# A change to a kernel

A Trainium2 kernel in Tile for eight cores. Each change is traced through the code before it is run; then its result is given, and at the end why.

## The reference

~~~python
import numpy as np
import jax
import jax.numpy as jnp
def _softmax(x, axis=-1):
    return jax.nn.softmax(x, axis=axis)
def _gelu(x):
    return jax.nn.gelu(x, approximate=True)
def _silu(x):
    return jax.nn.silu(x)
def _sigmoid(x):
    return jax.nn.sigmoid(x)
def _layernorm(x, axis=-1, eps=1e-05):
    m = jnp.mean(x, axis=axis, keepdims=True)
    v = jnp.var(x, axis=axis, keepdims=True)
    return (x - m) / jnp.sqrt(v + eps)
def _scatter_add(tgt, idx, src, axis=0):
    return tgt.at[idx].add(src)
def _segment_sum(src, seg, n):
    return jax.ops.segment_sum(src, seg, n)
kernel_name = 'mk_xattn_ffn_d1_seqx_r4_fa3e8d'
def setup_float32(seed: int=0):
    np.random.seed(seed)
    _w = jnp.asarray
    def _rec_inputs():
        import jax
        import jax.numpy as jnp
        _rk = jax.random.key(0)
        x = -0.0002928 + 1 * jax.random.normal(jax.random.fold_in(_rk, 1), (8, 256, 512), jnp.float32)
        _lenS = 256 - jax.random.randint(jax.random.fold_in(_rk, 7), (8,), 0, max(1, 256 // 4) + 1, jnp.int32)
        _lenS2 = 256 - jax.random.randint(jax.random.fold_in(_rk, 8), (8,), 0, max(1, 256 // 4) + 1, jnp.int32)
        fside_S2_0 = -0.00337071 + 1.01897 * jax.random.normal(jax.random.fold_in(_rk, 11), (256,), jnp.float32)
        _ctx_2048P = jax.random.normal(jax.random.fold_in(_rk, 12), (8, 16, 512), jnp.float32)
        _ctx_2048c = jax.random.dirichlet(jax.random.fold_in(_rk, 512), 0.3 * jnp.ones((16,), jnp.float32), (8, 256))
        _ctx_2048t = jnp.einsum('bsk,bkd->bsd', _ctx_2048c, _ctx_2048P)
        _ctx_2048t = _ctx_2048t * jax.lax.rsqrt(jnp.mean(jnp.square(_ctx_2048t)) + 1e-12) * 0.953939
        ctx_2048 = 0.000675642 + 1.00031 * (_ctx_2048t + 0.3 * jax.random.normal(jax.random.fold_in(_rk, 612), (8, 256, 512), jnp.float32))
        return (x, fside_S2_0, ctx_2048)
    x, fside_S2_0, ctx_2048 = _rec_inputs()
    def _L0_xattn_setup():
        import jax, jax.numpy as jnp
        import numpy as np
        key = jax.random.key(0)
        ks = jax.random.split(key, 5)
        B, D, L, NH = (2, 256, 512, 8)
        H = D // NH
        return {'v': jax.random.normal(ks[0], (B, D, L), jnp.float32), 'k': jax.random.normal(ks[1], (H, L), jnp.float32) * 0.1, 'bias': jax.random.normal(ks[2], (D,), jnp.float32), 'x1': jax.random.normal(ks[3], (B, D, L), jnp.float32), 'x2': jax.random.normal(ks[4], (B, D, L), jnp.float32), 'num_heads': NH}
    _L0_xattn_all = _L0_xattn_setup()
    _L0_xattn_in = {k: v for k, v in _L0_xattn_all.items() if k in ('k',)}
    del _L0_xattn_all
    def _L0_ffn_setup():
        import jax, jax.numpy as jnp
        import numpy as np
        HIDDEN = 512
        N_EXPERTS = 8
        N_SHARED = 2
        TOP_K = 2
        MOE_FF = 352
        SHARED_FF = N_SHARED * MOE_FF
        SCALE = 2.5
        BATCH, SEQ = (2, 256)
        key = jax.random.key(0)
        ks = jax.random.split(key, 8)
        s = 0.02
        return {'hidden_states': jax.random.normal(ks[0], (BATCH, SEQ, HIDDEN), jnp.float32), 'gate_w': jax.random.normal(ks[1], (N_EXPERTS, HIDDEN), jnp.float32) * s, 'shared_wg': jax.random.normal(ks[2], (SHARED_FF, HIDDEN), jnp.float32) * s, 'shared_wu': jax.random.normal(ks[3], (SHARED_FF, HIDDEN), jnp.float32) * s, 'shared_wd': jax.random.normal(ks[4], (HIDDEN, SHARED_FF), jnp.float32) * s, 'exp_wg': jax.random.normal(ks[5], (N_EXPERTS, MOE_FF, HIDDEN), jnp.float32) * s, 'exp_wu': jax.random.normal(ks[6], (N_EXPERTS, MOE_FF, HIDDEN), jnp.float32) * s, 'exp_wd': jax.random.normal(ks[7], (N_EXPERTS, HIDDEN, MOE_FF), jnp.float32) * s}
    _L0_ffn_all = _L0_ffn_setup()
    _L0_ffn_in = {k: v for k, v in _L0_ffn_all.items() if k in ('gate_w', 'shared_wg', 'shared_wu', 'shared_wd', 'exp_wg', 'exp_wu', 'exp_wd')}
    del _L0_ffn_all
    return {'x': x, 'fside_S2_0': fside_S2_0, 'ctx_2048': ctx_2048, 'L0_xattn_k': _L0_xattn_in['k'], 'L0_ffn_gate_w': _L0_ffn_in['gate_w'], 'L0_ffn_shared_wg': _L0_ffn_in['shared_wg'], 'L0_ffn_shared_wu': _L0_ffn_in['shared_wu'], 'L0_ffn_shared_wd': _L0_ffn_in['shared_wd'], 'L0_ffn_exp_wg': _L0_ffn_in['exp_wg'], 'L0_ffn_exp_wu': _L0_ffn_in['exp_wu'], 'L0_ffn_exp_wd': _L0_ffn_in['exp_wd']}
def reference_float32(x, fside_S2_0, ctx_2048, L0_xattn_k, L0_ffn_gate_w, L0_ffn_shared_wg, L0_ffn_shared_wu, L0_ffn_shared_wd, L0_ffn_exp_wg, L0_ffn_exp_wu, L0_ffn_exp_wd):
    import jax
    import jax.numpy as jnp
    def _L0_xattn_ref(v, k, bias, x1, x2, num_heads):
        import jax, jax.numpy as jnp
        import numpy as np
        B, D, L = v.shape
        H = D // num_heads
        fft_size = 2 * L
        vr = v.reshape(B, H, num_heads, L)
        x1r = x1.reshape(B, H, num_heads, L)
        x2r = x2.reshape(B, H, num_heads, L)
        kv = vr[:, :, :, None, :] * x2r[:, :, None, :, :]
        k_f = jnp.fft.rfft(k.astype(jnp.float32), n=fft_size)
        y = jnp.fft.irfft(jnp.fft.rfft(kv, n=fft_size) * k_f[None, :, None, None, :], n=fft_size)[..., :L]
        skip = bias.astype(jnp.float32).reshape(H, num_heads)[None, :, :, None, None]
        y = y + kv * skip
        out = jnp.einsum('bhijl,bhil->bhjl', y, x1r)
        return out.reshape(B, D, L)
    def _L0_ffn_ref(hidden_states, gate_w, shared_wg, shared_wu, shared_wd, exp_wg, exp_wu, exp_wd):
        import jax, jax.numpy as jnp
        import numpy as np
        HIDDEN = 512
        N_EXPERTS = 8
        N_SHARED = 2
        TOP_K = 2
        MOE_FF = 352
        SHARED_FF = N_SHARED * MOE_FF
        SCALE = 2.5
        BATCH, SEQ = (2, 256)
        B, S, D = hidden_states.shape
        T = B * S
        xf = hidden_states.reshape(T, D)
        scores = jax.nn.sigmoid(xf @ gate_w.T)
        topk_w, topk_idx = jax.lax.top_k(scores, TOP_K)
        topk_w = topk_w / (topk_w.sum(axis=-1, keepdims=True) + 1e-20)
        topk_w = topk_w * SCALE
        shared_out = jax.nn.silu(xf @ shared_wg.T) * (xf @ shared_wu.T) @ shared_wd.T
        h = jax.nn.silu(jnp.einsum('td,efd->etf', xf, exp_wg)) * jnp.einsum('td,efd->etf', xf, exp_wu)
        all_out = jnp.einsum('etf,edf->etd', h, exp_wd)
        picked = all_out[topk_idx, jnp.arange(T)[:, None]]
        routed_out = (topk_w[..., None] * picked).sum(axis=1)
        return (shared_out + routed_out).reshape(B, S, D)
    x = x + _L0_xattn_ref(_layernorm(x, axis=-1), L0_xattn_k, fside_S2_0, ctx_2048, ctx_2048, 8)
    x = x + _L0_ffn_ref(_layernorm(x, axis=-1), L0_ffn_gate_w, L0_ffn_shared_wg, L0_ffn_shared_wu, L0_ffn_shared_wd, L0_ffn_exp_wg, L0_ffn_exp_wu, L0_ffn_exp_wd)
    return x
_drawn_inputs = setup_float32
def setup_float32(seed=0):
    import zlib
    import numpy as np
    out = dict(_drawn_inputs(seed))
    spreads = {}
    factors = {'L0_ffn_gate_w': 5.244,
     'L0_ffn_shared_wg': 5.792,
     'L0_ffn_shared_wu': 5.672,
     'L0_ffn_shared_wd': 5.672,
     'L0_ffn_exp_wg': 4.618,
     'L0_ffn_exp_wu': 4.499,
     'L0_ffn_exp_wd': 4.514}
    for name, (base, spread) in spreads.items():
        noise = np.random.default_rng([zlib.crc32(name.encode()), seed]).standard_normal(out[name].shape)
        drawn = base * np.exp(spread * noise) if base else spread * noise
        out[name] = jnp.asarray(drawn.astype(out[name].dtype))
    for name, factor in factors.items():
        out[name] = (out[name] * factor).astype(out[name].dtype)
    return out
def setup_inputs():
    return {k: jnp.asarray(v).astype(jnp.bfloat16) for k, v in setup_float32(0).items()}
def reference(**inputs):
    out = reference_float32(**{k: v.astype(jnp.float32) for k, v in inputs.items()})
    return jax.tree.map(lambda v: v.astype(jnp.bfloat16), out)
~~~

## The kernel

This version passes the check below.

~~~python
from concourse import bass, mybir
from concourse.replica_groups import get_cc_xor_peer_info
AX = ("core_a", "core_b", "hbm")
F32, F32R, F16, BF, I32 = mybir.dt.float32, mybir.dt.float32r, mybir.dt.float16, mybir.dt.bfloat16, mybir.dt.int32
ALU = mybir.AluOpType
ACT = mybir.ActivationFunctionType
NE, FF, SF, D = 8, 352, 704, 512
SC = 64
def input_shard_spec():
    return {
        "x": (None, AX, None),
        "ctx_2048": (None, AX, None),
        "L0_xattn_k": (AX, None),
        "fside_S2_0": (AX,),
    }
def kernel(tc, ins, outs):
    nc = tc.nc
    x, ctx, k, skip = ins["x"], ins["ctx_2048"], ins["L0_xattn_k"], ins["fside_S2_0"]
    gw = ins["L0_ffn_gate_w"]
    out = outs[0]
    V, S, P, T = nc.vector, nc.scalar, nc.gpsimd, nc.tensor
    with tc.sbuf_pool(name="const", bufs=1) as cp, tc.sbuf_pool(name="wts", bufs=1) as wp, \
            tc.sbuf_pool(name="act", bufs=1) as ap, tc.sbuf_pool(name="work", bufs=2) as wk, \
            tc.psum_pool(name="ps", bufs=2) as psp:
        def bank(shape, dt, name, tag):
            return psp.tile(shape, dt, name=name, tag=tag, bufs={"mi": 2, "yy": 4, "ac": 2}[tag])
        x_sb = cp.tile([128, 2, 512], BF, name="x_sb")
        c_sb = cp.tile([128, 2, 512], BF, name="c_sb")
        TT = cp.tile([128, 4, 512], BF, name="TT")
        sk = cp.tile([16, 2], BF, name="sk")
        E16 = cp.tile([16, 128], BF, name="E16")
        skf = cp.tile([128, 2], F32, name="skf")
        gwn = cp.tile([8, 512], BF, name="gwn")
        kpad = cp.tile([4, 640], BF, name="kpad")
        tl = cp.tile([128, 1], F32, name="tl")
        def tok_src(t, tt):
            return bass.AP(t, tt * 16 * 512, [[512, 16], [32 * 512, 8], [1, 512]])
        V.memset(kpad[:, 0:128], 0.0)
        V.memset(tl[:], 0.0)
        kp = kpad[:]
        wgT = wp.tile([128, 4, NE * FF], BF, name="wgT")
        wuT = wp.tile([128, 4, NE * FF], BF, name="wuT")
        wdT = wp.tile([128, 3, NE, D], BF, name="wdT")
        sgT = wp.tile([128, 4, SF], BF, name="sgT")
        suT = wp.tile([128, 4, SF], BF, name="suT")
        sdT = wp.tile([128, 6, D], BF, name="sdT")
        wg, wu, wd = ins["L0_ffn_exp_wg"], ins["L0_ffn_exp_wu"], ins["L0_ffn_exp_wd"]
        order = tc.manual_schedule(engines={mybir.EngineType.SP, mybir.EngineType.Activation, mybir.EngineType.PE,
                                            mybir.EngineType.DVE, mybir.EngineType.Pool})
        order.__enter__()
        nc.sync.dma_start(out=x_sb[:, 0, :], in_=tok_src(x, 0))
        S.dma_start(out=kpad[:, 128:640], in_=k[:, :])
        nc.sync.dma_start(out=c_sb[:, 0, :], in_=tok_src(ctx, 0))
        S.dma_start(out=x_sb[:, 1, :], in_=tok_src(x, 1))
        S.dma_start(out=c_sb[:, 1, :], in_=tok_src(ctx, 1))
        S.activation(out=tl[:], in_=tl[:], func=ACT.Silu)
        S.dma_start(out=sk[:], in_=bass.AP(skip, 0, [[1, 16], [16, 2]]))
        S.dma_start(out=gwn[:], in_=gw[:, :])
        for h in range(4):
            nc.sync.dma_start(out=TT[:, h, :], in_=bass.AP(kp.tensor, kpad[h : h + 1, 128:129].offset, [[kp.ap[0][0], 1], [-1, 128], [1, 512]]))
        nc.sync.dma_start_transpose(out=sgT[:], in_=ins["L0_ffn_shared_wg"][:, :])
        nc.sync.dma_start_transpose(out=suT[:], in_=ins["L0_ffn_shared_wu"][:, :])
        nc.sync.dma_start_transpose(out=sdT[:, 0:5, :], in_=ins["L0_ffn_shared_wd"][:, 0:640])
        nc.sync.dma_start_transpose(out=sdT[:, 5:6, :], in_=ins["L0_ffn_shared_wd"][:, 576:704])
        for e in range(0, NE, 2):
            for o, i in ((wgT, wg), (wuT, wu)):
                nc.sync.dma_start_transpose(out=o[:, :, e * FF : (e + 2) * FF], in_=i[e : e + 2].rearrange("e f d -> (e f) d"))
        for e in range(0, NE, 4):
            nc.sync.dma_start_transpose(out=wdT[:, 0:2, e : e + 4, :].rearrange("p b e d -> p b (e d)"), in_=wd[e : e + 4, :, 0:256].rearrange("e d f -> (e d) f"))
            nc.sync.dma_start_transpose(out=wdT[:, 2:3, e : e + 4, :].rearrange("p b e d -> p b (e d)"), in_=wd[e : e + 4, :, 224:352].rearrange("e d f -> (e d) f"))
        warm = cp.tile([128, 512], BF, name="warm")
        ones = cp.tile([128, 128], F32, name="ones")
        oneb = cp.tile([128, 128], BF, name="oneb")
        idf = cp.tile([128, 128], F32, name="idf")
        idb = cp.tile([128, 128], BF, name="idb")
        idh = cp.tile([128, 128], F16, name="idh")
        idr = cp.tile([128, 128], F32R, name="idr")
        ut = cp.tile([128, 128], BF, name="ut")
        ET = cp.tile([16, 128], BF, name="ET")
        iota = cp.tile([128, 128], F16, name="iota")
        ebase = cp.tile([128, 8], F32, name="ebase")
        eps = cp.tile([128, 1], F32, name="eps")
        mhalf = cp.tile([128, 1], F32, name="mhalf")
        V.memset(warm[:], 0.0)
        V.memset(ones[:], 1.0)
        V.memset(eps[:], 1e-5)
        V.memset(mhalf[:], -0.5)
        V.memset(ebase[:], 2.718281828459045)
        P.affine_select(out=idf[:], in_=ones[:], pattern=[[-1, 128]], compare_op=ALU.is_equal, fill=0.0, base=0, channel_multiplier=1)
        P.affine_select(out=ET[:], in_=ones[0:16, :], pattern=[[-8, 2], [0, 8], [-1, 8]], compare_op=ALU.is_equal, fill=0.0, base=0, channel_multiplier=1)
        P.affine_select(out=E16[:], in_=ones[0:16, :], pattern=[[-1, 16], [0, 8]], compare_op=ALU.is_equal, fill=0.0, base=0, channel_multiplier=1)
        V.tensor_copy(idh[:], idf[:])
        V.tensor_copy(idb[:], idf[:])
        P.tensor_copy(idr[:], idf[:])
        wps = bank([128, 512], F32, "wps", "mi")
        for i in range(9):
            T.matmul(wps[:], lhsT=warm[:, 0:128], rhs=warm[:], start=True, stop=True)
        at_open = tc.sbuf_pool(name="att", bufs=2)
        at = at_open.__enter__()
        G = cp.tile([128, 2, 128], F32R, name="G")
        gwT = cp.tile([128, 4, 8], BF, name="gwT")
        xT = ap.tile([128, 4, 256], F16, name="xT")
        cT = ap.tile([128, 4, 256], F16, name="cT")
        x1 = ap.tile([128, 2, 512], F32, name="x1")
        xlT = ap.tile([128, 4, 256], F16, name="xlT")
        xn = ap.tile([128, 2, 512], F16, name="xn")
        xnT = ap.tile([128, 4, 256], F16, name="xnT")
        def ln_stats(src, nm):
            st = wk.tile([128, 6], F32, name="st")
            mv = wk.tile([128, 2], F32, name="mv" + nm)
            rs = wk.tile([128, 1], F32, name="rs" + nm)
            V.bn_stats(out=st[:], in_=src)
            V.bn_aggr(out=mv[:], in_=st[:])
            P.tensor_tensor(rs[:], mv[:, 1:2], eps[:], ALU.add)
            P.tensor_tensor(rs[:], rs[:], mhalf[:], ALU.pow)
            return mv, rs
        vt, st1 = {}, {}
        accs = [bank([128, 512], F32, f"acc{t}", "ac") for t in range(2)]
        def turn_ctx(tt):
            tq = bank([128, 4, 128], BF, "tpc", "mi")
            for lc in range(4):
                T.transpose(tq[:, lc, :], c_sb[:, tt, lc * 128 : (lc + 1) * 128], idb[:])
            S.copy(cT[:, :, tt * 128 : (tt + 1) * 128], tq[:])
        def norm(tt):
            mv, rs = st1[tt]
            v = at.tile([128, 512], F16, name="v")
            V.tensor_scalar(out=v[:], in0=x_sb[:, tt, :], scalar1=mv[:, 0:1], scalar2=rs[:], op0=ALU.subtract, op1=ALU.mult)
            vt[tt] = v
        def turn_val(tt):
            v = vt[tt]
            tp = bank([128, 4, 128], F16, "tpv", "mi")
            for lc in range(4):
                T.transpose(tp[:, lc, :], v[:, lc * 128 : (lc + 1) * 128], idh[:])
            (S.copy if tt else V.tensor_copy)(xT[:, :, tt * 128 : (tt + 1) * 128], tp[:])
        sks = {}
        def skip_sum():
            skp = bank([128, 2], F32, "skp", "mi")
            T.matmul(skp[:], lhsT=E16[:], rhs=sk[:], start=True, stop=True)
            S.copy(skf[:], skp[:])
            gps = bank([128, 128], F32, "gps", "mi")
            T.matmul(gps[:], lhsT=ET[:], rhs=ET[:], start=True, stop=True)
            for tt in range(2):
                S.activation(out=G[:, tt, :], in_=gps[:], func=ACT.Copy, scale=skf[:, tt : tt + 1])
        def skip_prod(tt):
            pr = at.tile([128, 512], F32R, name="pr")
            P.tensor_tensor(pr[:], vt[tt][:], c_sb[:, tt, :], ALU.mult)
            sks[tt] = pr
        def skip_term(tt):
            sps = bank([128, 512], F32, "sps", "mi")
            T.matmul(sps[:], lhsT=G[:, tt, :], rhs=sks[tt][:], start=True, stop=True)
            ss = at.tile([128, 512], F32, name="ss")
            S.copy(ss[:], sps[:])
            sm = at.tile([128, 512], F32R, name="sm")
            P.tensor_tensor(sm[:], ss[:], c_sb[:, tt, :], ALU.mult)
            sks[tt] = sm
        def add_skip(tt):
            T.matmul(accs[tt][:], lhsT=idr[:], rhs=sks[tt][:], start=False, stop=False, skip_group_check=True)
        kvs, zs = {}, {}
        def make_kv(pr2, lc, second=V):
            for hh, eng in enumerate((V, second)):
                t0 = pr2 * 128 + hh * 64
                t = at.tile([128, 8, 8, 8], F16, name=f"kv{lc}_{hh}")
                eng.tensor_tensor(
                    t[:],
                    xT[:, lc, t0 : t0 + 64].rearrange("p (i b) -> p i b", b=8).unsqueeze(2).to_broadcast([128, 8, 8, 8]),
                    cT[:, lc, t0 : t0 + 64].rearrange("p (j b) -> p j b", b=8).unsqueeze(1).to_broadcast([128, 8, 8, 8]),
                    ALU.mult)
                kvs[pr2, lc, hh] = t
        def conv(pr2, a, share=False):
            z = at.tile([128, 8, 2, 64], F16, name="z", bufs=3)
            zs[pr2, a] = z
            for hh in range(2):
                t0 = pr2 * 128 + hh * 64
                y = bank([128, 512], F32, "y", "yy")
                for m in range(a + 1):
                    dl = a - m
                    T.matmul(y[:], lhsT=TT[:, 2 * pr2 + hh, dl * 128 : (dl + 1) * 128],
                             rhs=kvs[pr2, m, hh][:].rearrange("p i j b -> p (i j b)"), start=(m == 0), stop=(m == a))
                cb = cT[:, a, t0 : t0 + 64].rearrange("p (i b) -> p i b", b=8).unsqueeze(2).to_broadcast([128, 8, 8, 8])
                eng = V
                if share and hh:
                    ys = at.tile([128, 512], F32, name="ys")
                    S.copy(ys[:], y[:])
                    y, eng = ys, P
                eng.tensor_tensor(z[:, :, hh, :].rearrange("p i (j b) -> p i j b", b=8), y[:].rearrange("p (i j b) -> p i j b", i=8, j=8), cb, ALU.mult)
        def start_acc(tt):
            T.matmul(accs[tt][:], lhsT=idb[:], rhs=x_sb[:, tt, :], start=True, stop=False, skip_group_check=True)
        def fold(pr2, a):
            for i in range(8):
                T.matmul(accs[pr2][:, a * 128 : (a + 1) * 128], lhsT=zs[pr2, a][:, i].rearrange("p h t -> p (h t)"), rhs=idh[:],
                         start=False, stop=(i == 7 and a == 3), skip_group_check=True)
        def router_consts():
            gtp = bank([128, 4, 8], BF, "gtp", "mi")
            for dc in range(4):
                T.transpose(gtp[:, dc, :], gwn[:, dc * 128 : (dc + 1) * 128], idb[0:8, 0:8])
            S.copy(gwT[:], gtp[:])
            V.memset(oneb[:], 1.0)
            P.affine_select(out=ut[:], in_=ones[:], pattern=[[1, 128]], compare_op=ALU.is_gt, fill=0.0, base=0, channel_multiplier=-1)
            P.iota(iota[:], pattern=[[1, 128]], base=-1000, channel_multiplier=0, allow_small_or_imprecise_dtypes=True)
        mask = ap.tile([128, 2, 8], BF, name="mask")
        wn = ap.tile([128, 2, 8], F16, name="wn")
        posm = ap.tile([128, 2, 8], F16, name="posm")
        sel = ap.tile([128, 2, NE, SC], F16, name="sel")
        selw = ap.tile([128, 2, NE, SC], F16, name="selw")
        selT = ap.tile([128, 4, 2, 128], F16, name="selT")
        xg = ap.tile([128, 4, 4, 4, SC], F16, name="xg")
        hh = ap.tile([128, NE, 3, 2 * SC], BF, name="hh")
        R = {}
        def router_stats(tt):
            R["st", tt] = ln_stats(accs[tt][:], "2")
            S.copy(x1[:, tt, :], accs[tt][:])
        def router_norm(tt):
            mv, rs = R["st", tt]
            t32 = wk.tile([128, 512], F32, name="t32")
            xl = wk.tile([128, 512], F16, name="xl")
            V.tensor_scalar(out=xn[:, tt, :], in0=x1[:, tt, :], scalar1=mv[:, 0:1], scalar2=rs[:], op0=ALU.subtract, op1=ALU.mult)
            V.tensor_scalar(out=t32[:], in0=x1[:, tt, :], scalar1=mv[:, 0:1], scalar2=rs[:], op0=ALU.subtract, op1=ALU.mult)
            V.tensor_tensor(xl[:], t32[:], xn[:, tt, :], ALU.subtract)
            R["xl", tt] = xl
        def router_turn(tt, low):
            src = R["xl", tt] if low else xn[:, tt, :]
            tp = bank([128, 4, 128], F16, "tpm", "mi")
            for dc in range(4):
                T.transpose(tp[:, dc, :], src[:, dc * 128 : (dc + 1) * 128], idh[:])
            S.copy((xlT if low else xnT)[:, :, tt * 128 : (tt + 1) * 128], tp[:])
        def router_top(tt):
            ts = slice(tt * 128, (tt + 1) * 128)
            lg = bank([128, 8], F32, "lg", "mi")
            for n, w in enumerate((xnT, xlT)):
                for dc in range(4):
                    T.matmul(lg[:], lhsT=w[:, dc, ts], rhs=gwT[:, dc, :], start=(n == 0 and dc == 0), stop=(n == 1 and dc == 3))
            lgs = wk.tile([128, 8], F32, name="lgs")
            sg = wk.tile([128, 8], F32, name="sgm")
            m8 = wk.tile([128, 8], F32, name="m8")
            V.max(out=m8[:], in_=lg[:])
            V.tensor_scalar(out=mask[:, tt, :], in0=lg[:], scalar1=m8[:, 1:2], scalar2=None, op0=ALU.is_ge)
            S.copy(lgs[:], lg[:])
            R["top", tt] = lgs, sg, m8
        def router_exp(tt):
            lgs, sg, _ = R["top", tt]
            V.tensor_scalar(out=sg[:], in0=lgs[:], scalar1=-1.0, scalar2=80.0, op0=ALU.mult, op1=ALU.min)
            P.tensor_tensor(sg[:], ebase[:], sg[:], ALU.pow)
        def router_slots(tt):
            pos = bank([128, 8], F32, "pos", "mi")
            T.matmul(pos[:], lhsT=ut[:], rhs=mask[:, tt, :], start=True, stop=True)
            V.scalar_tensor_tensor(out=posm[:, tt, :], in0=mask[:, tt, :], scalar=-1000.0, in1=pos[:], op0=ALU.mult, op1=ALU.add)
            for dst, src in ORD[tt]:
                n = len(range(8)[src])
                V.tensor_tensor(sel[:, tt, dst, :], iota[:, 0:SC].unsqueeze(1).to_broadcast([128, n, SC]),
                                posm[:, tt, src].unsqueeze(2).to_broadcast([128, n, SC]), ALU.is_equal)
        def router_weights(tt):
            lgs, sg, m8 = R["top", tt]
            mk = wk.tile([128, 8], F32, name="mk")
            ssum = wk.tile([128, 1], F32, name="ssum")
            V.tensor_scalar(out=sg[:], in0=sg[:], scalar1=1.0, scalar2=None, op0=ALU.add)
            V.reciprocal(sg[:], sg[:])
            V.scalar_tensor_tensor(out=mk[:], in0=lgs[:], scalar=m8[:, 1:2], in1=sg[:], op0=ALU.is_ge, op1=ALU.mult, accum_out=ssum[:])
            V.tensor_scalar(out=ssum[:], in0=ssum[:], scalar1=1e-20, scalar2=None, op0=ALU.add)
            V.reciprocal(ssum[:], ssum[:])
            V.tensor_scalar(out=wn[:, tt, :], in0=mk[:], scalar1=ssum[:], scalar2=2.5, op0=ALU.mult, op1=ALU.mult)
            for dst, src in ORD[tt]:
                n = len(range(8)[src])
                P.tensor_tensor(selw[:, tt, dst, :], sel[:, tt, dst, :], wn[:, tt, src].unsqueeze(2).to_broadcast([128, n, SC]), ALU.mult)
        ORD = [[(slice(0, 8), slice(0, 8))], [(slice(1, 8, 2), slice(0, 8, 2)), (slice(0, 8, 2), slice(1, 8, 2))]]
        oacc = []
        sh = {}
        def shared_up(tt, b2):
            gu = bank([128, 2, 2, 128], F32, "gu", "yy")
            for q, w in ((0, sgT), (1, suT)):
                for n in range(2):
                    b = 2 * b2 + n
                    f0 = b * 128 if b < 5 else 576
                    for dc in range(4):
                        T.matmul(gu[:, q, n, :], lhsT=w[:, dc, f0 : f0 + 128], rhs=xnT[:, dc, tt * 128 : (tt + 1) * 128],
                                 start=(dc == 0), stop=(dc == 3))
            sg = wk.tile([128, 2, 128], BF, name="ssg")
            h = wk.tile([128, 2, 128], BF, name="shh", bufs=3)
            S.activation(out=sg[:], in_=gu[:, 0], func=ACT.Silu)
            sh[tt, b2] = h, sg, gu
        def shared_mul(tt, b2):
            h, sg, gu = sh[tt, b2]
            V.tensor_tensor(h[:], sg[:], gu[:, 1], ALU.mult)
            sh[tt, b2] = h
        def shared_down(tt, b2):
            for n in range(2):
                b = 2 * b2 + n
                kk = 64 if b == 4 else 128
                T.matmul(oacc[tt][:], lhsT=sh[tt, b2][0:kk, n, :], rhs=sdT[0:kk, b, :], start=(b == 0), stop=False, skip_group_check=True)
        xa = xg[:]
        XG = xa.ap[0][0]
        def gather(tt, engines):
            for dc in range(4):
                gp = bank([128, NE * SC], F32, "gp", "yy")
                T.matmul(gp[:], lhsT=xn[:, tt, dc * 128 : (dc + 1) * 128], rhs=sel[:, tt].rearrange("p e s -> p (e s)"), start=True, stop=True)
                first, step = ((0, 3), (2, -1))[tt]
                dst = bass.AP(xa.tensor, xa.offset + (dc * 16 + first) * SC, [[XG, 128], [4 * SC, 4], [step * SC, 2], [1, SC]])
                engines[dc](dst, gp[:].rearrange("p (a q s) -> p a q s", a=4, q=2))
        def slots_first(tt):
            stp = bank([128, 4, 128], F16, "stp", "mi")
            for a in range(4):
                T.transpose(stp[:, a, :], selw[:, tt, 2 * a : 2 * a + 2, :].rearrange("p e s -> p (e s)"), idh[:])
            (S.copy if tt else V.tensor_copy)(selT[:, :, tt, :], stp[:])
        def gate_up(e):
            gp = bank([128, 3, 128], F32, "ge", "yy")
            up = bank([128, 3, 128], F32, "ue", "yy")
            for q, w in ((gp, wgT), (up, wuT)):
                for b in range(3):
                    f0 = e * FF + (0, 128, 224)[b]
                    for dc in range(4):
                        T.matmul(q[:, b, :], lhsT=w[:, dc, f0 : f0 + 128], rhs=xg[:, dc, e // 2, 2 * (e % 2) : 2 * (e % 2) + 2, :].rearrange("p t s -> p (t s)"),
                                 start=(dc == 0), stop=(dc == 3))
            sg = wk.tile([128, 3, 128], BF, name="rsg")
            S.activation(out=sg[:], in_=gp[:], func=ACT.Silu)
            V.tensor_tensor(hh[:, e], sg[:], up[:], ALU.mult)
        st1[0] = ln_stats(x_sb[:, 0, :], "1_0")
        turn_ctx(0)
        norm(0)
        st1[1] = ln_stats(x_sb[:, 1, :], "1_1")
        turn_val(0)
        make_kv(0, 0)
        make_kv(0, 1, P)
        start_acc(0)
        conv(0, 0, True)
        norm(1)
        turn_ctx(1)
        make_kv(0, 2)
        skip_prod(0)
        conv(0, 1)
        turn_val(1)
        skip_prod(1)
        fold(0, 0)
        make_kv(0, 3)
        skip_sum()
        conv(0, 2)
        fold(0, 1)
        skip_term(0)
        make_kv(1, 0)
        make_kv(1, 1)
        conv(0, 3)
        router_consts()
        fold(0, 2)
        skip_term(1)
        start_acc(1)
        make_kv(1, 2)
        conv(1, 0)
        add_skip(0)
        fold(0, 3)
        router_stats(0)
        make_kv(1, 3)
        conv(1, 1)
        fold(1, 0)
        router_norm(0)
        conv(1, 2)
        fold(1, 1)
        conv(1, 3)
        router_turn(0, False)
        router_turn(0, True)
        add_skip(1)
        fold(1, 2)
        router_top(0)
        fold(1, 3)
        router_stats(1)
        oacc.append(bank([128, 512], F32, "o0", "ac"))
        shared_up(0, 0)
        shared_mul(0, 0)
        shared_up(0, 1)
        router_norm(1)
        router_exp(0)
        shared_mul(0, 1)
        shared_up(0, 2)
        router_slots(0)
        router_turn(1, False)
        shared_down(0, 0)
        router_turn(1, True)
        shared_down(0, 1)
        shared_mul(0, 2)
        router_top(1)
        gather(0, [S.copy] * 4)
        at_open.__exit__(None, None, None)
        ov_open = tc.sbuf_pool(name="late", bufs=1)
        ov = ov_open.__enter__()
        oacc.append(bank([128, 512], F32, "o1", "ac"))
        router_slots(1)
        shared_down(0, 2)
        shared_up(1, 0)
        router_exp(1)
        gather(1, [V.tensor_copy, S.copy, V.tensor_copy, S.copy])
        shared_mul(1, 0)
        shared_up(1, 1)
        shared_mul(1, 1)
        router_weights(0)
        shared_up(1, 2)
        shared_mul(1, 2)
        router_weights(1)
        cnt = bank([128, 16], F32, "cnt", "mi")
        T.matmul(cnt[:], lhsT=oneb[:], rhs=mask[:].rearrange("p t e -> p (t e)"), start=True, stop=True)
        cmax = ap.tile([128, 1], F32, name="cmax")
        cmi = ap.tile([128, 1], I32, name="cmi")
        V.tensor_reduce(out=cmax[:], in_=cnt[:], axis=mybir.AxisListType.X, op=ALU.max)
        V.tensor_copy(cmi[:], cmax[:])
        every = [ov.tile([128, 8, 2, 256], BF, name=f"every{q}") for q in range(2)]
        for e in range(NE):
            gate_up(e)
            if e in (3, 5):
                slots_first((e - 3) // 2)
        for b2 in range(3):
            shared_down(1, b2)
        order.__exit__(None, None, None)
        tc.no_sync_barrier()
        over = nc.values_load(cmi[0:1, 0:1], min_val=0, max_val=128)
        with tc.If(over > SC):
            with tc.For_i(0, NE, 1) as e:
                s2 = ov.tile([128, 2, SC], F16, name="s2")
                w2 = ov.tile([128, 2, SC], F16, name="w2")
                wT2 = ov.tile([SC, 2, 128], F16, name="wT2")
                xg2 = ov.tile([128, 4, 2, SC], F16, name="xg2")
                h2 = ov.tile([128, 3, 2, SC], BF, name="h2")
                g2 = ov.tile([128, 3, 128], BF, name="g2")
                ye2 = ov.tile([SC, 512], BF, name="ye2")
                for tt in range(2):
                    V.tensor_tensor(s2[:, tt, :], iota[:, SC : 2 * SC], posm[:, tt, bass.ds(e, 1)].to_broadcast([128, SC]), ALU.is_equal)
                    V.tensor_tensor(w2[:, tt, :], s2[:, tt, :], wn[:, tt, bass.ds(e, 1)].to_broadcast([128, SC]), ALU.mult)
                    gp = bank([128, 4, SC], F32, "gp2", "yy")
                    for dc in range(4):
                        T.matmul(gp[:, dc, :], lhsT=xn[:, tt, dc * 128 : (dc + 1) * 128], rhs=s2[:, tt, :], start=True, stop=True)
                    V.tensor_copy(xg2[:, :, tt, :], gp[:])
                    tp = bank([SC, 128], F16, "tp2", "mi")
                    T.transpose(tp[:], w2[:, tt, :], idh[:])
                    V.tensor_copy(wT2[:, tt, :], tp[:])
                g3 = bank([128, 3, 128], F32, "g3", "yy")
                u3 = bank([128, 3, 128], F32, "u3", "yy")
                for q, w in ((g3, wgT), (u3, wuT)):
                    for b in range(3):
                        for dc in range(4):
                            T.matmul(q[:, b, :], lhsT=w[:, dc, bass.ds(e * FF + (0, 128, 224)[b], 128)], rhs=xg2[:, dc].rearrange("p t s -> p (t s)"),
                                     start=(dc == 0), stop=(dc == 3))
                S.activation(out=g2[:], in_=g3[:], func=ACT.Silu)
                V.tensor_tensor(h2[:].rearrange("p b t s -> p b (t s)"), g2[:], u3[:], ALU.mult)
                for tt in range(2):
                    yp = bank([SC, 512], F32, "yp2", "mi")
                    for b in range(3):
                        kk = 96 if b == 1 else 128
                        T.matmul(yp[:], lhsT=h2[0:kk, b, tt, :], rhs=wdT[0:kk, b, bass.ds(e, 1), :].rearrange("p e d -> p (e d)"), start=(b == 0), stop=(b == 2))
                    V.tensor_copy(ye2[:], yp[:])
                    ep = bank([128, 512], F32, "ep", "yy")
                    T.matmul(ep[:], lhsT=wT2[:, tt, :], rhs=ye2[:], start=True, stop=True)
                    V.tensor_tensor(x1[:, tt, :], x1[:, tt, :], ep[:], ALU.add)
        def down(a, q):
            yp = bank([128, 2, 256], F32, "yp", "yy")
            for n in range(2):
                e = 2 * a + n
                for b in range(3):
                    kk = 96 if b == 1 else 128
                    T.matmul(yp[:, n, :], lhsT=hh[0:kk, e, b, :], rhs=wdT[0:kk, b, e, 256 * q : 256 * q + 256], start=(b == 0), stop=(b == 2), skip_group_check=True)
            ys = wk.tile([128, 2, 256], BF, name="yse", bufs=4)
            S.copy(ys[0:64], yp[0:64])
            yb = ys[64:128, 1, :]
            V.tensor_copy(bass.AP(yb.tensor, yb.offset, [yb.ap[0], [-256, 2], [1, 256]]), yp[64:128])
            return ys
        def combine(a, q, tt, ys):
            T.matmul(oacc[tt][:, 256 * q : 256 * q + 256], lhsT=selT[:, a, tt, :], rhs=ys[:, tt, :], start=False, stop=(a == 3), skip_group_check=True)
        def finish(q, tt):
            V.tensor_tensor(every[q][:, 0, tt, :], oacc[tt][:, 256 * q : 256 * q + 256], x1[:, tt, 256 * q : 256 * q + 256], ALU.add)
        def store(q, tt):
            nc.sync.dma_start(
                out=bass.AP(out, tt * 16 * 512 + 256 * q, [[512, 16], [256 * 512, 8], [32 * 512, 8], [1, 256]]),
                in_=every[q][:, :, tt, :])
        def send(cc, n, q, tts):
            def part(r):
                return every[q][:, r, tts, :].rearrange("p t l -> p (t l)")
            for arm in tc.SwitchCoreId([mybir.EngineType.Pool, mybir.EngineType.SP], n=128):
                rank = arm.logical % 8
                base = arm.logical - rank
                if rank:
                    to = get_cc_xor_peer_info(arm.logical, rank)
                    cc.remote_dma(part(rank), part(0), remote_sem=cc.sems[n], pid=to.peer_pid, routing_id=to.peer_routing_id, dma_engine_mask=to.peer_dma_mask)
                else:
                    if n == 0:
                        cc.wait_entry_barrier(synchronizes=[])
                    inc = sum(bin(get_cc_xor_peer_info(base + r, r).peer_dma_mask).count("1") for r in range(1, 8))
                    cc.wait_inc(cc.sems[n], inc, acquire=[every[q][:, 1:8, tts, :]])
                    for tt in range(tts.start, tts.stop):
                        store(q, tt)
        with tc.collective(replica_groups=[list(range(8))], shared_outs=[e[:] for e in every], sems=3) as cc:
            ys = [[down(0, 0)], []]
            for a in range(1, 4):
                ys[0].append(down(a, 0))
                for tt in range(2):
                    combine(a - 1, 0, tt, ys[0][a - 1])
            ys[1].append(down(0, 1))
            for tt in range(2):
                combine(3, 0, tt, ys[0][3])
                finish(0, tt)
            send(cc, 0, 0, slice(0, 2))
            for a in range(1, 4):
                ys[1].append(down(a, 1))
            for a in range(3):
                for tt in range(2):
                    combine(a, 1, tt, ys[1][a])
            for tt in range(2):
                combine(3, 1, tt, ys[1][3])
                finish(1, tt)
                send(cc, 1 + tt, 1, slice(tt, tt + 1))
        ov_open.__exit__(None, None, None)
~~~

## The check

Each version is built for the chip and then run in the instruction-level simulator with its race detector on. The run must end, and the outputs must be finite and agree with the reference within bounds. A version can fail by a data race, a semaphore race, a deadlock, NaN or inf, wrong values, a read of memory that it has not written, or a refusal by the build. The simulator fills memory that was never written with NaN and refuses most reads of bytes that still belong to an earlier tile. Tile gives a tile its slot at its first write; tiles of one tag take their slots in the order in which the code first writes them, while other ready work may be reordered; a deadlock over slots is found when the kernel is built.

## Change 1, to the kernel above

~~~diff
--- before.py
+++ after.py
@@ -151,10 +151,12 @@
             ss = at.tile([128, 512], F32, name="ss")
             S.copy(ss[:], sps[:])
             sm = at.tile([128, 512], F32R, name="sm")
-            P.tensor_tensor(sm[:], ss[:], c_sb[:, tt, :], ALU.mult)
+            P.tensor_tensor(ss[:], ss[:], c_sb[:, tt, :], ALU.mult)
+            P.tensor_tensor(sm[:], ss[:], x_sb[:, tt, :], ALU.add)
             sks[tt] = sm
         def add_skip(tt):
-            T.matmul(accs[tt][:], lhsT=idr[:], rhs=sks[tt][:], start=False, stop=False, skip_group_check=True)
+            for c0, c1 in ((0, 384), (384, 512)):
+                T.matmul(accs[tt][:, c0:c1], lhsT=idr[:], rhs=sks[tt][:, c0:c1], start=(c0 > 0), stop=False, skip_group_check=True)
         kvs, zs = {}, {}
         def make_kv(pr2, lc, second=V):
             for hh, eng in enumerate((V, second)):
@@ -183,12 +185,10 @@
                     S.copy(ys[:], y[:])
                     y, eng = ys, P
                 eng.tensor_tensor(z[:, :, hh, :].rearrange("p i (j b) -> p i j b", b=8), y[:].rearrange("p (i j b) -> p i j b", i=8, j=8), cb, ALU.mult)
-        def start_acc(tt):
-            T.matmul(accs[tt][:], lhsT=idb[:], rhs=x_sb[:, tt, :], start=True, stop=False, skip_group_check=True)
         def fold(pr2, a):
             for i in range(8):
                 T.matmul(accs[pr2][:, a * 128 : (a + 1) * 128], lhsT=zs[pr2, a][:, i].rearrange("p h t -> p (h t)"), rhs=idh[:],
-                         start=False, stop=(i == 7 and a == 3), skip_group_check=True)
+                         start=(i == 0 and a < 3), stop=(i == 7 and a == 3), skip_group_check=True)
         def router_consts():
             gtp = bank([128, 4, 8], BF, "gtp", "mi")
             for dc in range(4):
@@ -319,7 +319,6 @@
         turn_val(0)
         make_kv(0, 0)
         make_kv(0, 1, P)
-        start_acc(0)
         conv(0, 0, True)
         norm(1)
         turn_ctx(1)
@@ -340,7 +339,6 @@
         router_consts()
         fold(0, 2)
         skip_term(1)
-        start_acc(1)
         make_kv(1, 2)
         conv(1, 0)
         add_skip(0)
@@ -355,8 +353,8 @@
         conv(1, 3)
         router_turn(0, False)
         router_turn(0, True)
+        fold(1, 2)
         add_skip(1)
-        fold(1, 2)
         router_top(0)
         fold(1, 3)
         router_stats(1)
~~~

### Trace

1. The hunks, in the diff's order:
   - `skip_term`: the Pool product now goes in place into `ss` (F32), and a second Pool op writes `sm` (F32R) as `ss + x_sb`.
   - `add_skip`: one matmul over 512 columns becomes two, `0:384` with start False and `384:512` with start True, into `accs[tt]` (tag "ac").
   - `start_acc` and its two calls are removed.
   - `fold`: `start=(i == 0 and a < 3)`.
   - Calls: `fold(1, 2)` now precedes `add_skip(1)`.

2. Are the new Pool operands legal, and written in time? `ss` is SBUF F32 filled by `S.copy(ss[:], sps[:])`. `x_sb[:, tt, :]` is bf16 SBUF, loaded by the opening DMAs and already read by `ln_stats`. Neither lies in PSUM. In place, each element is read and written at the same address, and Tile tracks the read-after-write on `ss`. The sum is `skip*c + x`, so the residual x that `start_acc` used to supply now arrives through `idr`. Shapes are [128, 512] throughout. The arithmetic regrouping closes.

3. Is any read of `accs` left without a writer? Columns 0:384 are written by folds 0..2, and 384:512 first by the second `add_skip` matmul, then by `fold(pr2, 3)`. For half 0 the calls run `fold(0, 0)`, `fold(0, 1)`, `fold(0, 2)`, `add_skip(0)`, `fold(0, 3)`. For half 1 they run `fold(1, 0)`, `fold(1, 1)`, `fold(1, 2)`, `add_skip(1)`, `fold(1, 3)`, thanks to the moved call. Every byte is written before `router_stats`, so no unwritten read arises.

4. Which columns does a start clear? `accs[tt]` is [128, 512] F32, 2048 bytes per partition, exactly one bank over four quadrants. The Trainium skill's PSUM page states that a matmul with `first_mm` clears the written bits of the whole 2 KiB bank on the quadrants it writes, leaving the data; a matmul without it overwrites where the bit is clear. Each fold matmul has M = 128, so it covers all four quadrants.

5. Half 0 by hand:
   - `fold(0, 0)`, i=0: start True clears the bank and writes columns 0:128, setting their bits. For i=1, a middle i=4 and the last i=7, start is False and the bits are set, so they add. Columns 0:128 hold the complete sum.
   - `fold(0, 1)`, i=0: start True clears all 512 columns' bits, including 0:128. Data of 0:128 stays; bits are now set on 128:256 only. i=1..7 add.
   - `fold(0, 2)`, i=0: start True clears again; bits are set on 256:384 only.
   - `add_skip(0)`, c0=0: start False over 0:384. Columns 256:384 have bits set and add. Columns 0:256 have bits clear, so `skip*c + x` overwrites the two finished convolution sums.

6. Does a later step restore them? The c0=384 matmul has start True, clears all bits, and writes 384:512. `fold(0, 3)` has a=3, so start is False for every i; bits on 384:512 are set and the eight products add. This part is right. Nothing rewrites 0:256. Half 1 follows the same sequence and also loses 0:256.

7. Could a different TensorE order help? `manual_schedule` names PE, and the Trainium skill says matmuls complete in program order. Any two folds with starts before the skip add still leave only the latest one's bits set. `skip_group_check=True` on these matmuls asks for no group complaint, and the PSUM page says the chip raises no error for this mistake.

8. Remaining places. The "ac" order is still accs[0] at `fold(0, 0)`, accs[1] at `fold(1, 0)`, then o0 and o1, whose writes follow the matching `router_stats`. With two slots no cycle appears. `z` has three buffers; by `conv(1, 3)`, `fold(1, 0)` has been issued, so the moved `fold(1, 2)` holds nothing extra back. `ss` and `sm` have two buffers for two calls.

9. How large is the error? Half of the 512 columns of every token lose the convolution term. With k of spread 0.1 over up to 512 lags and eight summed heads, that term is of order several units beside x of order one. It also changes the LayerNorm and routing. All values stay finite.

10. Weighing: the lost sums of step 5 are certain on every schedule, and no earlier build or race fault was found. The forecast is finite but wrong output; the remaining doubt is whether the simulator clears bits across the bank as the chip does.

Verdict before the run: it gives wrong values (chance of passing: 6 in 100).

### Result

The version gave wrong values.

~~~text
AssertionError: relative error 6.261598e-01 > 2e-2
assert 0.6261598050847131 < 0.02
~~~

## Trying a fix

Step 5 found it: each later start on the one-bank `accs[tt]` clears the bits of finished columns, so `add_skip` overwrites sums in 0:256, giving relative error 6.261598e-01 against 2e-2. One start, at `fold(pr2, 0)`, suffices; later first writes find clear bits.

~~~diff
--- before.py
+++ after.py
@@ -157,5 +157,5 @@
         def add_skip(tt):
             for c0, c1 in ((0, 384), (384, 512)):
-                T.matmul(accs[tt][:, c0:c1], lhsT=idr[:], rhs=sks[tt][:, c0:c1], start=(c0 > 0), stop=False, skip_group_check=True)
+                T.matmul(accs[tt][:, c0:c1], lhsT=idr[:], rhs=sks[tt][:, c0:c1], start=False, stop=False, skip_group_check=True)
         kvs, zs = {}, {}
         def make_kv(pr2, lc, second=V):
@@ -189,5 +189,5 @@
             for i in range(8):
                 T.matmul(accs[pr2][:, a * 128 : (a + 1) * 128], lhsT=zs[pr2, a][:, i].rearrange("p h t -> p (h t)"), rhs=idh[:],
-                         start=(i == 0 and a < 3), stop=(i == 7 and a == 3), skip_group_check=True)
+                         start=(i == 0 and a == 0), stop=(i == 7 and a == 3), skip_group_check=True)
         def router_consts():
             gtp = bank([128, 4, 8], BF, "gtp", "mi")
~~~

`fold(pr2, 0)` clears the bank once per half. Folds 1 and 2 overwrite on i=0 and add afterwards; the skip matmul then adds over 0:384 and overwrites 384:512, and fold 3 adds there. Tiles and their order are unchanged. The remaining risks are a refusal of a non-starting first write and rounding of the residual in F32R; both look small. Chance of passing: 90 in 100.

The patched version passed the check.

The pass confirms that one start per bank is enough: slices whose bits are clear take their first write by overwriting. The patch cures the fault and takes back only the extra starts; `start_acc` stays removed and the residual stays in `sm`. The two edited lines were tested together, so neither is proven alone by a run. By the code the `fold` line carries the cure: the start on `384:512` in `add_skip` comes after the last write to 0:384 and, as step 6 found, does no harm there. The patched version was not run on a chip. The code shows no other place to mend.

## Why change 1 failed

The deciding rule is on the Trainium skill's PSUM page: a start clears the written bits of the whole bank on the quadrants it writes, and a matmul without start overwrites where the bit is clear. Before the change, the one full-width start in `start_acc` set the bits of all 512 columns, and every later matmul only added. The same page measured this clearing on trn2, so a chip would be harmed too, with no error raised.

The trace in hindsight. The trace's forecast was right, and steps 4 and 5 decided it. Step 9's size of several units was an estimate, and its 512 lags are too many for the lost columns: columns 0:256 sum over at most 256 lags. The measured error was not traced to the lost columns one by one. The failing result and the pass of the patched version together settle the doubt in step 10: the values behave as the bank-wide clear predicts. No second fault showed.

To carry over. When one full-width start is replaced by starts on column slices of the same PSUM bank, list the written bits after each start: on the quadrants that the start writes, any slice written earlier to which a later matmul without start must still add will be overwritten.
